# A change to a kernel

A Trainium2 kernel in raw Bass for eight cores. Each change is traced through the code before it is run; then its result is given, and at the end why.

## The inputs

From the reference program:

~~~python
kernel_name = 'mk_flamingo_gated_d1_seqx_r8_214b67'
~~~

The reference program's inputs, by name, type and shape, before any split over the cores:

~~~text
x: float32 [32, 64, 256]
ctx_2048: float32 [32, 64, 256]
g_xattn: float32 [1]
g_ffn: float32 [1]
L0_xattn_Wq: float32 [512, 64]
L0_xattn_Wkv: float32 [1024, 64]
L0_xattn_Wout: float32 [64, 512]
L0_xattn_bout: float32 [64]
L0_ffn_gate_w: float32 [8, 256]
L0_ffn_w1: float32 [8, 128, 256]
L0_ffn_w2: float32 [8, 256, 128]
L0_ffn_w3: float32 [8, 128, 256]
L0_ffn_ws1: float32 [128, 256]
L0_ffn_ws2: float32 [256, 128]
L0_ffn_ws3: float32 [128, 256]
~~~

## The kernel

This version passes the check below. Parts that the changes do not touch are left out, as marked.

~~~python
from contextlib import ExitStack
import numpy as np
import concourse.bass as bass
from concourse import mybir
F32 = mybir.dt.float32
F32R = mybir.dt.float32r
ALU = mybir.AluOpType
ACT = mybir.ActivationFunctionType
AX = mybir.AxisListType
CORES = 8
P = 128
B_ALL, C, N = 32, 64, 256
B = B_ALL // CORES
HEADS, DH = 8, 64
E_ROUTED, INTER = 8, 128
EXPERTS = E_ROUTED + 1
D = N
PAIRS = B // 2
TOK = B * C
JB = N // P
DB = D // P
EPS = 1e-5
LAG = 2
SECONDS_AFTER = {4: [0], 5: [1], 6: [2, 3], 7: [4], 8: [5, 6], 9: [7], 10: [8]}
SPLIT_AFTER = {4: [2], 5: [3, 4], 6: [5], 7: [6]}
ADDED_AFTER = {3: [0], 4: [1], 5: [2], 6: [3], 7: [4], 8: [5, 6]}
LATE = EXPERTS - 2
EARLY = 4
BUSY = {"start": 18, "products": 3, "keys": 2, "tokens": 1}
G_BUFS = LAG + 1
SPLIT_IN = {1: [0], 2: [1], 3: [2], 4: [3], 5: [4, 5], 6: [6], 7: []}
LOW_IN = {1: [], 2: [0, 1], 3: [], 4: [2, 3], 5: [4, 5], 6: [], 7: [6]}
AT_ONCE = 1
W_COLS = 2 * DB * INTER + D
UC = C + 1
K_ID, K_EARLIER = 0, P
K_GATE = K_EARLIER + E_ROUTED ** 2
K_BO = K_GATE + 2
K_ROUTE = K_BO + 1
K_COLS = K_ROUTE + DB * E_ROUTED
HALF = HEADS // 2
HALVES, DUOS = 2 * B, 4 * B
LAST = B - 1
TURNS = range(1, HALVES)
STEP = C // 2
MAX_ROWS = C + STEP + 1
COLS = 64
GROUPS = [(0, 1, 2), (3, 4, 5), (6, 7)]
LAST_GROUPS = [(0, 1), (2, 3), (4,), (5,), (6,), (7,)]
NG = len(GROUPS)
LAST_BANKS = NG * LAST + len(LAST_GROUPS) - 2
RING_PAIRS = 3
def uses_in(n):
    scores, maxima, keys = -n % RING_PAIRS, (1 - n) % RING_PAIRS, (2 - n) % RING_PAIRS
    other = [("Y", 0, keys)] if n == HALVES - 2 else []
    if n == 1:
        uses = [("S", 2 * n + 3, maxima), ("G", n + 2, keys), ("V", n - 1, keys), ("P", 2 * n + 1, scores), ("S", 2 * n + 4, maxima), ("M", n + 1, scores)]
    elif n == HALVES - 1:
        uses = [("P", 2 * n, scores), ("X", 0, maxima), ("P", 2 * n + 1, scores)]
    else:
        uses = [("P", 2 * n, scores), ("G", n + 2, keys), ("V", n - 1, keys), ("S", 2 * n + 3, maxima), ("M", n + 1, maxima if other else keys)]
        uses += [*other, ("S", 2 * n + 4, maxima), ("P", 2 * n + 1, scores)]
    many = {"P": DUOS, "S": 2 * HALVES, "G": HALVES, "V": 2 * LAST, "M": HALVES, "Y": 1, "X": 1}
    return [((use, i), pair) for use, i, pair in uses if i < many[use] and (use, i) not in HEAD]
HEAD = {("G", 0): 0, ("S", 0): 1, ("S", 1): 2, ("G", 1): 0, ("P", 0): 1, ("M", 0): 2, ("S", 2): 0, ("P", 1): 1, ("S", 3): 2,
        ("G", 2): 0, ("M", 1): 1, ("S", 4): 1, ("P", 2): 2}
PAIRS_USED = [*HEAD.items()] + [use for n in TURNS for use in uses_in(n)]
RING, PAIR_OF = [[used[k] for used in PAIRS_USED] for k in range(2)]
RING_AT = {use: n for n, use in enumerate(RING)}
EARLIER = [max((m for m in range(n) if PAIR_OF[m] == PAIR_OF[n]), default=None) for n in range(len(RING))]
def beside_keys(v):
    return ("G", v + 3) in RING_AT
def values_done(b, half):
    return 1 + (2 * (b - 1) + half + 1 if b > 0 else 0)
def groups_of(b):
    return GROUPS if b < LAST else LAST_GROUPS
def group_of(b, h):
    grp = [h in heads for heads in groups_of(b)].index(True)
    return groups_of(b)[grp], NG * b + grp
def normed(m):
    return m + 1 if m < NG * LAST else NG * LAST + LAST_GROUPS[m - NG * LAST][-1] + 1
def shape_constants():
    k = np.zeros((P, K_GATE), np.float32)
    k[:, K_ID:K_ID + P] = np.eye(P)
    k[:, K_EARLIER:K_GATE] = np.tri(E_ROUTED, k=-1).reshape(-1)
    return k
def need(eng, sem, value):
    if value > 0:
        eng.wait_ge(sem, value)
def build(nc, wqk, wvo, small, xc, xres, w_all, out):
    with ExitStack() as stack:
        def sb(name, shape, dt=F32):
            return stack.enter_context(nc.sbuf_tensor(name, shape, dt))
        def sem(name):
            return stack.enter_context(nc.semaphore(name))
        kst = sb("kst", [P, K_COLS])
        wqk_s = sb("wqk_s", [P, HEADS // 2, 2 * C])
        wvo_s = sb("wvo_s", [P, HEADS // 2, 2 * C])
        ident_r = sb("ident_r", [P, P], F32R)
        sel = sb("sel", [P, 2, P], F32R)
        mf = sb("mf", [P, HEADS // 2, C])
        mh = sb("mh", [P, HEADS // 2, C], F32R)
        ml = sb("ml", [P, HEADS // 2, C], F32R)
        nf = sb("nf", [P, HEADS, C])
        nh = sb("nh", [P, HEADS, C], F32R)
        nl = sb("nl", [P, HEADS, C], F32R)
        tg = sb("tg", [P, 2])
        tgb = sb("tgb", [P, 1])
        warm = sb("warm", [P, 1])
        euler = sb("euler", [P, PAIRS, E_ROUTED])
        minus_half = sb("minus_half", [P, B])
        eps = sb("eps", [P, B])
        w_raw = [sb(f"w_raw{e}", [P, W_COLS]) for e in range(EXPERTS)]
        w_hi = [sb(f"w_hi{e}", [P, W_COLS], F32R) for e in range(EXPERTS)]
        w_lo = [sb(f"w_lo{e}", [P, W_COLS], F32R) for e in range(EXPERTS)]
        xc_s = sb("xc_s", [P, B, 2, N])
        bn6 = sb("bn6", [P, B, 6])
        mv = sb("mv", [P, B, 2])
        ve = sb("ve", [P, B])
        rstd = sb("rstd", [P, B])
        xn = [sb(f"xn{b}", [P, N]) for b in range(B)]
        xh = [sb(f"xh{b}", [P, N], F32R) for b in range(B)]
        xl = [sb(f"xl{b}", [P, N], F32R) for b in range(B)]
        ch = [None] + [sb(f"ch{b}", [P, N], F32R) for b in range(1, B)]
        cl = [None] + [sb(f"cl{b}", [P, N], F32R) for b in range(1, B)]
        kh = [sb(f"kh{q}", [P, 2, N], F32R) for q in range(3)]
        kl = [sb(f"kl{q}", [P, 2, N], F32R) for q in range(3)]
        u = [sb(f"u{q}", [P, JB, HEADS, UC]) for q in range(2)]
        zeros = sb("zeros", [P, 1], F32R)
        nmax_first = sb("nmax_first", [P, JB, P], F32R)
        mx_first = sb("mx_first", [P, N], F32R)
        nmax = [sb(f"nmax{q}", [P, JB, P], F32R) for q in range(2)]
        mx = [sb(f"mx{q}", [P, N], F32R) for q in range(2)]
        ex = [sb(f"ex{q}", [P, 2, JB, N]) for q in range(4)]
        rz = sb("rz", [P, B, HEADS * JB])
        o = [sb(f"o{q}", [P, HEADS, JB, C]) for q in range(2)]
        acc = [sb(f"acc{t}", [P, JB, 2, C]) for t in range(PAIRS)]
        xr = sb("xr", [P, PAIRS, D])
        x1 = sb("x1", [P, PAIRS, D])
        bn6t = sb("bn6t", [P, PAIRS, 6])
        mvt = sb("mvt", [P, PAIRS, 2])
        vet = sb("vet", [P, PAIRS])
        rstdt = sb("rstdt", [P, PAIRS])
        tn = sb("tn", [P, PAIRS, D])
        xt = sb("xt", [P, DB, TOK])
        xth = sb("xth", [P, DB, TOK], F32R)
        xtl = sb("xtl", [P, DB, TOK], F32R)
        logit = sb("logit", [P, PAIRS, E_ROUTED])
        top = sb("top", [P, PAIRS])
        score = sb("score", [P, PAIRS, E_ROUTED])
        left = sb("left", [P, PAIRS, E_ROUTED])
        ties = sb("ties", [P, PAIRS, E_ROUTED, E_ROUTED])
        beats = sb("beats", [P, PAIRS, E_ROUTED, E_ROUTED])
        rank = sb("rank", [P, PAIRS, E_ROUTED])
        total = sb("total", [P, PAIRS])
        comb = sb("comb", [P, PAIRS, EXPERTS])
        hs = [sb(f"hs{q}", [P, TOK]) for q in range(2)]
        g = [sb(f"g{q}", [P, TOK]) for q in range(G_BUFS)]
        gh = [sb(f"gh{q}", [P, TOK], F32R) for q in range(G_BUFS)]
        gl = [sb(f"gl{q}", [P, TOK], F32R) for q in range(G_BUFS)]
        ys = [sb(f"ys{q}", [P, D]) for q in range(2)]
        ring_banks = stack.enter_context(nc.psum_tensor("ring_banks", [P, RING_PAIRS, 2, 512], F32))
        pa_banks = stack.enter_context(nc.psum_tensor("pa_banks", [P, 2, 512], F32))
        pa = [pa_banks[:, t, :] for t in range(2)]
        phu = [ring_banks[:, 2, 0, :], ring_banks[:, 2, 1, :], ring_banks[:, 0, 1, :], ring_banks[:, 1, 1, :]]
        def gate_of(e):
            return phu[e % len(phu)][:, 0:TOK]
        def up_of(e):
            return phu[(e + (e == EXPERTS - 1)) % len(phu)][:, TOK:2 * TOK]
        def hidden_of(e):
            return {LATE: phu[3][:, 0:TOK], EXPERTS - 1: phu[0][:, TOK:2 * TOK]}[e] if e >= LATE else g[e % G_BUFS][:, :]
        def by_tokens(e):
            return phu[e].rearrange("p (t m i) -> p t m i", t=PAIRS, i=INTER)
        def by_pairs(t):
            return t.rearrange("p (t i) -> p t i", t=PAIRS)
        def gate_and_up(e):
            return [by_tokens(e)[:, :, m, :] for m in range(2)] if e < EARLY else [by_pairs(gate_of(e)), by_pairs(up_of(e))]
        py = [pa, [ring_banks[:, q, 0, :] for q in range(2)]]
        def result_of(e, t):
            return (phu[2 + t] if e == LATE else py[t][min(e, LATE) % 2])[:, 0:D]
        mprod = ring_banks[:, 2, :, 0:HEADS // 4 * C].rearrange("p i (k c) -> p i k c", c=C)
        nprod = pa_banks[:, :, 0:HEADS // 2 * C].rearrange("p o (k c) -> p o k c", c=C)
# ... lines 183 to 255 left out
        ghi_done = sem("ghi_done")
        glo_done = sem("glo_done")
        glo_late = sem("glo_late")
        comb_done = sem("comb_done")
        y2_filled = [sem(f"y2_filled{t}") for t in range(PAIRS)]
        ys_done = sem("ys_done")
        y2_done = [sem(f"y2_done{t}") for t in range(PAIRS)]
        out_done = sem("out_done")
        def rows_of(g):
            return slice(C * g, C * g + C)
        def ring_of(use, i):
            return ring_banks[:, PAIR_OF[RING_AT[use, i]], :, :]
        def filled(eng, use, i):
            eng.wait_ge(ring_filled, RING_AT[use, i] + 1)
        def turned_rows(t):
            return ring_banks[:, 0, 1, 0:D].rearrange("p (d i) -> p d i", i=P) if t < PAIRS - 1 else pa_banks[:, 0:DB, 0:P]
        def by_duos(t):
            return t[:, :, :].rearrange("r (i p g) c -> r p i (g c)", p=2, g=2)
        def by_halves(t):
            return t.rearrange("r p (i g) c -> r p i (g c)", g=2)
        def w1_of(w, m, db):
            return w[:, (m * DB + db) * INTER:(m * DB + db + 1) * INTER]
        def w13_of(w, db):
            return w[:, 0:2 * DB * INTER].rearrange("p (m d i) -> p d m i", m=2, i=INTER)[:, db, :, :]
        def split_of(e):
            return (glo_early, e + 1) if e < EARLY else (glo_done, e - EARLY + 1) if e < LATE else (glo_late, e - LATE + 1)
        def w2_of(w):
            return w[:, 2 * DB * INTER:]
        def sums_bank(m):
            return ring_banks[:, m - LAST_BANKS, 0, :] if m >= LAST_BANKS else pa[m % 2]
        def group_units(t, heads):
            return t[:, 0:len(heads) * JB * UC].rearrange("p (k c) -> p k c", c=UC)
        def sums_of(t):
            return pa[1][:, N:2 * N] if t == PAIRS - 1 else ring_of("Y", t)[:, 0, 0:N]
        def logits_of(t):
            return ring_banks[:, 1, 0, E_ROUTED * t:E_ROUTED * (t + 1)]
        first_rows = ring_banks[0:MAX_ROWS, 0, :, N:N + JB * C]
        ZEROS = 3 + 2
        SEL = 1 + 4
# ... lines 295 to 317 left out
        def _(pe):
            def keep_busy(times, banks):
                for _ in range(times):
                    pe.matmul(banks[0:1, 0, 0:N], zeros[:, :], zeros[:, :].broadcast_to([P, N]), start=True, stop=True)
            def key_projections(i):
                pe.wait_ge(wqk_in[i], 16)
                for k in range(2 * i, 2 * i + 2):
                    for odd in range(2):
                        rows = rows_of(odd)
                        mm = pe.matmul(mprod[rows, i, k - 2 * i, :], wqk_s[rows, k, 0:C], wqk_s[rows, k, C:2 * C], start=True, stop=True)
                mm.then_inc(mprod_done, 1)
            def value_projections():
                pe.wait_ge(wvo_in, 16)
                for k in range(HEADS // 2):
                    for to in range(2):
                        for odd in range(2):
                            rows = rows_of(odd)
                            mm = pe.matmul(nprod[rows_of(to), odd, k, :], wvo_s[rows, k, 0:C], wvo_s[rows, k, C:2 * C], start=True, stop=True)
                mm.then_inc(nprod_done, 1)
# ... lines 337 to 385 left out
            def values_at_once():
                pe.wait_ge(nf_done, 1)
                for jb in range(JB):
                    rows = rows_of(jb)
                    mm = pe.matmul(pa[jb], xc_s[rows, 0, 1, P * jb:P * jb + P], nf[rows, :, :].rearrange("r h c -> r (h c)"), start=True, stop=True)
                mm.then_inc(first_values, 1)
# ... lines 392 to 406 left out
            def turned_maxima(out, of):
                for ib in range(JB):
                    for s in range(2):
                        rows = rows_of(s)
                        mm = pe.matmul(out[:, s, C * ib:C * ib + C], of[rows, ib, 0:MAX_ROWS], ident_r[rows, C * s:C * s + C], start=True, stop=True)
                return mm
            def max_rows(banks, m):
                pe.wait_ge(max_done, 2 * (m + 1))
                return turned_maxima(banks[0:MAX_ROWS, :, 0:JB * C], nmax[m % 2])
            def first_max_rows():
                pe.wait_ge(max_done, 1)
                pe.wait_ge(kh_done, 2)
                pe.wait_ge(consts_done, 1)
                pe.wait_ge(zero_done, ZEROS)
                turned_maxima(first_rows, nmax_first).then_inc(first_maxima, 1)
            def duo_products(banks, d):
                m, p = divmod(d, 2)
                b = m // 2
                pe.wait_ge(kl_done, m + 1)
                pe.wait_ge(xl_done, b + 1)
                for step, (w, moving) in enumerate(((kh, xh), (kl, xh), (kh, xl))):
                    for jb in range(JB):
                        for g in range(2):
                            rows = rows_of(g)
                            pe.matmul(banks[:, g, N * jb:N * jb + N], w[m % 3][rows, p, P * jb:P * jb + P], moving[b][rows, :],
                                      start=(step == 0 and jb == 0), stop=False)
            def duo_scores(banks, d):
# ... lines 434 to 436 left out
                if d == 0:
                    pe.wait_ge(sel_done, SEL)
                    pe.wait_ge(first_in, 1)
                else:
                    pe.wait_ge(mi_done, m + 1)
                rows_in = mx_first if d == 0 else mx[m % 2]
                for g in range(2):
                    rows = rows_of(g)
# ... lines 445 to 466 left out
            def turn_sums(banks, t):
                for p in range(2):
                    pe.wait_ge(acc_done[p], t + 1)
                for ib in range(JB):
                    mm = pe.transpose(sums_of(t)[:, P * ib:P * ib + P], acc[t][:, ib, :, :].rearrange("p b c -> p (b c)"), kst[:, K_ID:K_ID + P])
                return mm
            def residual_tokens(t):
                pe.wait_ge(xr_done, 1)
                pe.wait_ge(norm_done, normed(LAST_BANKS - 2))
                pe.matmul(sums_of(t), kst[:, K_ID:K_ID + P], xr[:, t, :], start=True, stop=False)
            def add_sums(t):
                pe.wait_ge(acc_done[0], t + 1)
                pe.wait_ge(norm_done, NG * LAST + HEADS)
                for ib in range(JB):
                    mm = pe.matmul(sums_of(t)[:, P * ib:P * ib + P], acc[t][:, ib, :, :].rearrange("p b c -> p (b c)"), kst[:, K_ID:K_ID + P],
                                   start=False, stop=(ib == JB - 1))
                return mm
            def turn_tokens(banks, t):
                for db in range(DB):
                    pe.wait_ge(tn_done, DB * t + db + 1)
                    mm = pe.transpose(turned_rows(t)[:, db, :], tn[:, t, P * db:P * db + P], kst[:, K_ID:K_ID + P])
                    if db < DB - 1:
                        mm.then_inc(turn_filled, 1)
                return mm
            def route(t):
                pe.wait_ge(xt_done, t + 1)
                for db in range(DB):
                    gate_t = kst[:, K_ROUTE + E_ROUTED * db:K_ROUTE + E_ROUTED * (db + 1)]
                    mm = pe.matmul(logits_of(t), xt[:, db, P * t:P * t + P], gate_t, start=(db == 0), stop=(db == DB - 1))
                return mm
# ... lines 497 to 500 left out
                    pe.wait_ge(xt_done, 1)
                for db in range(DB):
                    pe.wait_ge(xth_done, DB * t + db + 1)
                    pe.matmul(products, xth[:, db, cols], w13_of(w_hi[e], db), start=(db == 0), stop=False)
                    pe.matmul(products, xth[:, db, cols], w13_of(w_lo[e], db), start=False, stop=False)
                for db in range(DB):
                    pe.wait_ge(xtl_done, DB * t + db + 1)
                    mm = pe.matmul(products, xtl[:, db, cols], w13_of(w_hi[e], db), start=False, stop=(db == DB - 1))
                return mm
            def turn_hidden(e):
                pe.wait_ge(g_done, e + 1)
                for t in range(PAIRS):
                    mm = pe.transpose(phu[e][:, P * t:P * t + P], g[e % G_BUFS][:, P * t:P * t + P], kst[:, K_ID:K_ID + P])
                mm.then_inc(hidden_turned, 1)
            def first(e):
                pe.wait_ge(wl_done, e + 1)
                if e - len(phu) in range(EARLY):
                    pe.wait_ge(glo_early, e - len(phu) + 1)
                else:
                    need(pe, g_done, e - len(phu) + 1 + (e == EXPERTS - 1))
                for m, bank_ in enumerate((gate_of(e), up_of(e))):
                    for db in range(DB):
                        pe.matmul(bank_, w1_of(w_hi[e], m, db), xth[:, db, :], start=(db == 0), stop=False)
                        pe.matmul(bank_, w1_of(w_lo[e], m, db), xth[:, db, :], start=False, stop=False)
                    for db in range(DB):
                        mm = pe.matmul(bank_, w1_of(w_hi[e], m, db), xtl[:, db, :], start=False, stop=(db == DB - 1))
                    if e == EXPERTS - 1 and m == 0:
                        mm.then_inc(gate_filled, 1)
                mm.then_inc(hu_filled, 1)
            pe.wait_ge(nothing_done, 1)
            keep_busy(BUSY["start"], ring_of("G", 0))
            key_projections(0)
            ring("G", 0)
            key_projections(1)
            ring("S", 0)
            ring("S", 1)
            ring("G", 1)
            value_projections()
            first_max_rows()
            pe.wait_ge(max_done, 1)
            duo_products(ring_of("P", 0), 0)
            ring("P", 0)
            values_at_once()
            ring("M", 0)
            ring("S", 2)
            ring("P", 1)
            ring("S", 3)
            ring("G", 2)
            weighted(0)
            ring("M", 1)
            pe.wait_ge(max_done, 4)
            duo_products(ring_of("P", 2), 2)
            ring("S", 4)
            ring("P", 2)
            for n in TURNS:
                if n > 1:
                    ring("P", 2 * n)
                if n == 1:
                    ring("S", 2 * n + 3)
                    weighted(1)
                    ring("G", n + 2)
                    ring("V", n - 1)
                    ring("P", 2 * n + 1)
                    ring("S", 2 * n + 4)
                    weighted(2)
                    ring("M", n + 1)
                    continue
                ring("G", n + 2)
                ring("V", n - 1)
                ring("S", 2 * n + 3)
                weighted(2 * n - 1)
                if n < HALVES - 1:
                    weighted(2 * n)
                ring("M", n + 1)
                if n == HALVES - 2:
                    ring("Y", 0)
                if n == HALVES - 1:
                    ring("X", 0)
                ring("S", 2 * n + 4)
                ring("P", 2 * n + 1)
            weighted(DUOS - 2)
            weighted(DUOS - 1)
            residual_tokens(PAIRS - 1)
            hidden_by_tokens(0, 0)
            add_sums(PAIRS - 1).then_inc(ring_filled, 1)
            for e in range(1, EARLY - 1):
                hidden_by_tokens(e, 0)
            route(0)
            keep_busy(BUSY["tokens"], pa_banks)
            turn_tokens(None, PAIRS - 1).then_inc(ring_filled, 1)
            hidden_by_tokens(EARLY - 1, 0)
            def second(e):
                pe.wait_ge(*split_of(e))
                if e == 0:
                    pe.wait_ge(lg_done, 1)
                for t in range(PAIRS):
                    if e != LATE:
                        need(pe, (y2_done[0], ys_done)[t], min(e, LATE) - 1)
                    rows, y = slice(P * t, P * t + P), result_of(e, t)
                    pe.matmul(y, gh[e % G_BUFS][:, rows], w2_of(w_hi[e]), start=True, stop=False)
                    pe.matmul(y, gh[e % G_BUFS][:, rows], w2_of(w_lo[e]), start=False, stop=False)
                    mm = pe.matmul(y, gl[e % G_BUFS][:, rows], w2_of(w_hi[e]), start=False, stop=True)
                    mm.then_inc(y2_filled[t], 1)
            for e in range(EARLY):
                hidden_by_tokens(e, PAIRS - 1).then_inc(hu_filled, 1)
                if e == 0:
                    route(PAIRS - 1).then_inc(ring_filled, 1)
                if e >= LAG:
                    turn_hidden(e - LAG)
            for e in range(EARLY, EXPERTS + LAG):
                if e < EXPERTS:
                    first(e)
                for done in SECONDS_AFTER[e]:
                    second(done)
                if e - LAG < EARLY:
                    turn_hidden(e - LAG)
        @block.scalar
        def _(act):
            def context_high(b):
                act.wait_ge(*((xc1_in, 16) if b == 1 else (xc_in, 16)))
                act.activation(ch[b][:, :], xc_s[:, b, 1, :], ACT.Copy).then_inc(ch_done, 1)
            def key_weights(i):
                act.wait_ge(mprod_done, i + 1)
                act.activation(mf[:, 2 * i:2 * i + 2, :], mprod[:, i, :, :], ACT.Copy).then_inc(mf_done, 1)
            def value_weights():
                act.wait_ge(nprod_done, 1)
                act.activation(by_duos(nf), by_halves(nprod), ACT.Copy).then_inc(nf_done, 1)
            def keys_high(m):
                if not 0 <= m < HALVES:
                    return
                if m >= 3:
                    filled(act, "V", m - 3)
                else:
                    filled(act, "G", m)
                act.activation(kh[m % 3][:, :, :], ring_of("G", m)[:, :, 0:N], ACT.Copy).then_inc(kh_done, 1)
            def max_in(m):
                if not 0 <= m < HALVES:
                    return
                filled(act, "M", m)
                if m < 2:
                    act.wait_ge(mz_done, m + 2)
                act.activation(mx[m % 2][0:MAX_ROWS, :].rearrange("r (b s i) -> r b s i", s=2, i=C),
                               ring_of("M", m)[0:MAX_ROWS, :, 0:JB * C].rearrange("r s (b i) -> r b s i", i=C), ACT.Copy).then_inc(mi_done, 1)
            def first_max_in():
                act.wait_ge(first_maxima, 1)
                act.wait_ge(mz_done, 1)
                act.activation(mx_first[0:MAX_ROWS, :].rearrange("r (b s i) -> r b s i", s=2, i=C),
                               first_rows.rearrange("r s (b i) -> r b s i", i=C), ACT.Copy).then_inc(first_in, 1)
            def expo(d):
                if not 0 <= d < DUOS:
                    return
                filled(act, "P", d)
                need(act, av_filled, 2 * (d - 4) + 2)
                act.activation(ex[d % 4][:, :, :, :].rearrange("j g b i -> j g (b i)"), ring_of("P", d), ACT.Exp).then_inc(exp_done, 1)
            def first_values_out():
                act.wait_ge(first_values, 1)
                act.wait_ge(tanh_done, 1)
                act.activation(u[0][:, :, :, 0:C], pa_banks[:, :, :].rearrange("p b (h c) -> p b h c", c=C), ACT.Copy, scale=tg[:, 0:1]).then_inc(u_done, 1)
            def half_values_out(v):
                if v >= 2 * LAST:
                    return
                b, half = v // 2 + 1, v % 2
                filled(act, "V", v)
                need(act, av_filled, HEADS * (b - 1))
                act.activation(u[b % 2][:, :, HALF * half:HALF * (half + 1), 0:C],
                               ring_of("V", v)[:, :, N:2 * N].rearrange("p b (h c) -> p b h c", c=C), ACT.Copy, scale=tg[:, 0:1]).then_inc(u_done, 1)
            def weights_high(e):
                act.wait_ge(w_in[e], 16)
                act.activation(w_hi[e][:, :], w_raw[e][:, :], ACT.Copy).then_inc(wh_done, 1)
            def turned_high(t):
                if t < PAIRS - 1:
                    filled(act, "X", t)
                    act.activation(xth[:, :, P * t:P * t + P], turned_rows(t), ACT.Copy).then_inc(xth_done, DB)
                    return
                for db in range(DB):
                    act.wait_ge(*((turn_filled, (DB - 1) * t + db + 1) if db < DB - 1 else (ring_filled, len(RING) + 2)))
                    act.activation(xth[:, db, P * t:P * t + P], turned_rows(t)[:, db, :], ACT.Copy).then_inc(xth_done, 1)
            def turned(t):
                act.wait_ge(xtl_done, DB * (t + 1))
                act.activation(xt[:, :, P * t:P * t + P], turned_rows(t), ACT.Copy).then_inc(xt_done, 1)
            act.dma_start(xc_s[:, 0, 0, :], xc[:, 0, 0, :]).then_inc(x0_in, 16)
            act.dma_start(xc_s[:, 0, 1, :], xc[:, 0, 1, :]).then_inc(c0_in, 16)
            key_weights(0)
            keys_high(0)
            key_weights(1)
            act.wait_ge(mf_done, 2)
            act.activation(mh[:, :, :], mf[:, :, :], ACT.Copy).then_inc(mh_done, 1)
            keys_high(1)
            value_weights()
            first_max_in()
            act.wait_ge(small_in, 16)
            act.activation(tg[:, :], kst[:, K_GATE:K_GATE + 2], ACT.Tanh).then_inc(tanh_done, 1)
            expo(0)
            max_in(0)
            context_high(1)
            first_values_out()
            expo(1)
            keys_high(2)
            max_in(1)
            act.wait_ge(nf_done, 1)
            act.activation(nh[:, :, :], nf[:, :, :], ACT.Copy).then_inc(nh_done, 1)
            for n in TURNS:
                expo(2 * n)
                half_values_out(n - 1)
                keys_high(n + 2)
                if n % 2 and (n + 3) // 2 < B:
                    context_high((n + 3) // 2)
                if n == 1:
                    expo(2 * n + 1)
                    max_in(n + 1)
                    weights_high(0)
                    continue
                for e in SPLIT_IN[n]:
                    weights_high(e)
                max_in(n + 1)
                if n == HALVES - 1:
                    turned_high(0)
                expo(2 * n + 1)
            turned(0)
            for e in range(HALVES - 1, EXPERTS):
                weights_high(e)
            act.activation(warm[:, :], tg[:, 0:1], ACT.Silu).then_inc(table_done, 1)
            act.wait_ge(bnt_done, PAIRS)
            act.activation(x1[:, PAIRS - 1, :], sums_of(PAIRS - 1), ACT.Copy).then_inc(res_done, 1)
            turned_high(PAIRS - 1)
            turned(PAIRS - 1)
            def silu(e):
                act.wait_ge(*((hu_filled, e + 1) if e < EXPERTS - 1 else (gate_filled, 1)))
                need(act, g_done, e - 1)
                act.activation(by_pairs(hs[e % 2][:, :]), gate_and_up(e)[0], ACT.Silu).then_inc(silu_done, 1)
            def hidden_high(e):
                act.wait_ge(*((hidden_turned, e + 1) if e < EARLY else (g_done, e + 1)))
                need(act, y2_filled[1], e - G_BUFS + 1)
                act.activation(gh[e % G_BUFS][:, :], phu[e][:, 0:TOK] if e < EARLY else hidden_of(e), ACT.Copy).then_inc(ghi_done, 1)
            def result_out(e):
                act.wait_ge(y2_filled[1], e + 1)
                act.wait_ge(comb_done, 1)
                need(act, y2_done[1], e - 1)
                act.activation(ys[e % 2][:, :], result_of(e, 1), ACT.Copy, scale=comb[:, 1, e:e + 1]).then_inc(ys_done, 1)
            for e in range(EARLY):
                silu(e)
                if e == LAG:
                    hidden_high(0)
            hidden_high(1)
            for e in range(EARLY, EXPERTS - 1):
                silu(e)
                for done in SPLIT_AFTER[e]:
                    hidden_high(done)
                result_out(e - EARLY)
            result_out(EXPERTS - 1 - EARLY)
            hidden_high(EXPERTS - 2)
            silu(EXPERTS - 1)
            result_out(EXPERTS - LAG - 2)
            hidden_high(EXPERTS - 1)
            result_out(EXPERTS - LAG - 1)
        @block.vector
        def _(dve):
            for t in (nmax_first, *nmax):
                dve.memset(t[:, :, :].bitcast(F32), 0.0).then_inc(zero_done, 1)
            for q in range(2):
                dve.memset(u[q][:, :, :, C:UC], 1.0).then_inc(zero_done, 1)
            def stats(b):
                dve.wait_ge(*((x0_in, 16) if b == 0 else (xc1_in, 16) if b == 1 else (xc_in, 16)))
                dve.bn_stats(bn6[:, b, :], xc_s[:, b, 0, :]).then_inc(bn_done, 1)
            def aggregate(b):
                dve.wait_ge(bn_done, b + 1)
                dve.bn_aggr(mv[:, b, :], bn6[:, b, :]).then_inc(stats_done, 1)
            def norm_high(b):
                dve.wait_ge(rstd_done, min(b + 1, 3))
                dve.tensor_scalar(xh[b][:, :], xc_s[:, b, 0, :], mv[:, b, 0:1], rstd[:, b:b + 1], ALU.subtract, ALU.mult).then_inc(xh_done, 1)
            def norm_full(b):
                dve.tensor_scalar(xn[b][:, :], xc_s[:, b, 0, :], mv[:, b, 0:1], rstd[:, b:b + 1], ALU.subtract, ALU.mult).then_inc(xn_done, 1)
            def keys_low(m):
                if not 0 <= m < HALVES:
                    return
                if m == 1:
                    dve.wait_ge(first_in, 1)
                dve.wait_ge(kh_done, m + 1)
                dve.tensor_tensor(kl[m % 3][:, :, :], ring_of("G", m)[:, :, 0:N], kh[m % 3][:, :, :].bitcast(F32), ALU.subtract).then_inc(kl_done, 1)
            def maxima(s):
                if not 0 <= s < 2 * HALVES:
                    return
                m, p = divmod(s, 2)
                filled(dve, "S", s)
                to = nmax_first if s == 0 else nmax[m % 2]
                columns = to[:, :, :].rearrange("i b (g p c) -> i g b p c", p=2, c=STEP)[:, :, :, p, 0]
                dve.tensor_reduce(columns, ring_of("S", s).rearrange("i g (b j) -> i g b j", j=N), AX.X, ALU.max, negate=True).then_inc(max_done, 1)
            def denominators(b, grp):
                heads, m = groups_of(b)[grp], NG * b + grp
                dve.wait_ge(av_filled, HEADS * b + heads[-1] + 1)
                at = JB * heads[0]
                dve.reciprocal(rz[:, b, at:at + JB * len(heads)], group_units(sums_bank(m), heads)[:, :, C]).then_inc(rz_done, 1)
            def divide(b, grp):
                heads, m = GROUPS[grp], NG * b + grp
                dve.wait_ge(rz_done, m + 1)
                need(dve, acc_done[b % 2], b // 2)
                units, at = JB * len(heads), JB * heads[0]
                dve.tensor_tensor(o[b % 2].rearrange("p h b c -> p (h b) c")[:, at:at + units, :], group_units(sums_bank(m), heads)[:, :, 0:C],
                                  rz[:, b, at:at + units].unsqueeze(2).broadcast_to([P, units, C]), ALU.mult).then_inc(norm_done, 1)
            def divide_and_add(grp):
                heads, m = groups_of(LAST)[grp], NG * LAST + grp
                dve.wait_ge(rz_done, m + 1)
                for h in heads:
                    need(dve, norm_done, NG * LAST + h if h > 0 else 0)
                    for ib in range(JB):
                        unit, at = JB * heads.index(h) + ib, JB * h + ib
                        total, part, rest = acc[LAST // 2][:, ib, LAST % 2, :], group_units(sums_bank(m), heads)[:, unit, 0:C], rz[:, LAST, at:at + 1]
                        if h == 0:
                            ins = dve.tensor_scalar(total, part, rest, None, ALU.mult)
                        else:
                            ins = dve.scalar_tensor_tensor(out=total, in0=part, scalar=rest, in1=total, op0=ALU.mult, op1=ALU.add)
                    ins.then_inc(norm_done, 1)
            def normalized(d):
                if not 0 <= d < DUOS:
                    return
                b, k = divmod(d, 4)
                if b < LAST:
                    if k > 0:
                        denominators(b, k - 1)
                        divide(b, k - 1)
                else:
                    for grp, heads in enumerate(LAST_GROUPS):
                        if heads[-1] // 2 == k:
                            denominators(b, grp)
                            divide_and_add(grp)
            def residual(t):
                filled(dve, "Y", t)
                dve.wait_ge(xr_done, 1)
                dve.tensor_tensor(x1[:, t, :], sums_of(t), xr[:, t, :], ALU.add).then_inc(res_done, 1)
            def token_stats(t):
                if t < PAIRS - 1:
                    dve.wait_ge(res_done, t + 1)
                else:
                    dve.wait_ge(ring_filled, len(RING) + 1)
                dve.bn_stats(bn6t[:, t, :], x1[:, t, :] if t < PAIRS - 1 else sums_of(t)).then_inc(bnt_done, 1)
                dve.wait_ge(bnt_done, t + 1)
                dve.bn_aggr(mvt[:, t, :], bn6t[:, t, :]).then_inc(statt_done, 1)
            def token_norm(t):
                dve.wait_ge(res_done, t + 1)
                dve.wait_ge(rstdt_done, t + 1)
                for db in range(DB):
                    cols = slice(P * db, P * db + P)
                    dve.tensor_scalar(tn[:, t, cols], x1[:, t, cols], mvt[:, t, 0:1], rstdt[:, t:t + 1], ALU.subtract, ALU.mult).then_inc(tn_done, 1)
            def turned_low(t):
                cols = slice(P * t, P * t + P)
                if t < PAIRS - 1:
                    dve.wait_ge(xth_done, DB * (t + 1))
                    dve.tensor_tensor(xtl[:, :, cols], turned_rows(t), xth[:, :, cols].bitcast(F32), ALU.subtract).then_inc(xtl_done, DB)
                    return
                for db in range(DB):
                    dve.wait_ge(xth_done, DB * t + db + 1)
                    dve.tensor_tensor(xtl[:, db, cols], turned_rows(t)[:, db, :], xth[:, db, cols].bitcast(F32), ALU.subtract).then_inc(xtl_done, 1)
            def logits_out():
                dve.wait_ge(ring_filled, len(RING) + 3)
                dve.tensor_copy(logit[:, :, :].rearrange("p t e -> p (t e)"), ring_banks[:, 1, 0, 0:PAIRS * E_ROUTED]).then_inc(lg_done, 1)
# ... lines 856 to 908 left out
            def hidden_up(e):
                dve.wait_ge(silu_done, e + 1)
                if e == EXPERTS - 1:
                    dve.wait_ge(hu_filled, e + 1)
                if e >= G_BUFS:
                    dve.wait_ge(*split_of(e - G_BUFS))
                dve.tensor_tensor(by_pairs(hidden_of(e)), by_pairs(hs[e % 2][:, :]), gate_and_up(e)[1], ALU.mult).then_inc(g_done, 1)
            def hidden_low_early(e):
                dve.wait_ge(ghi_done, e + 1)
                dve.tensor_tensor(gl[e % G_BUFS][:, :], phu[e][:, 0:TOK], gh[e % G_BUFS][:, :].bitcast(F32), ALU.subtract).then_inc(glo_early, 1)
            def add_expert(e, t):
                dve.wait_ge(y2_filled[t], e + 1)
                need(dve, y2_done[t], e)
                dve.scalar_tensor_tensor(out=x1[:, t, :], in0=result_of(e, t), scalar=comb[:, t, e:e + 1], in1=x1[:, t, :],
                                         op0=ALU.mult, op1=ALU.add).then_inc(y2_done[t], 1)
            def over_experts(t):
                return t[:, :].unsqueeze(2).broadcast_to([P, PAIRS, E_ROUTED])
            def hidden_low_late(e):
                dve.wait_ge(ghi_done, e + 1)
                dve.tensor_tensor(gl[e % G_BUFS][:, :], hidden_of(e), gh[e % G_BUFS][:, :].bitcast(F32), ALU.subtract).then_inc(glo_late, 1)
            hidden_up(0)
            logits_out()
# ... lines 931 to 974 left out
            for e in range(LATE, EXPERTS):
                add_expert(e, 0)
            for e in range(LATE, EXPERTS):
                add_expert(e, 1)
        @block.gpsimd
        def _(pool):
            pool.memset(zeros[:, :].bitcast(F32), 0.0).then_inc(nothing_done, 1)
            pool.memset(minus_half[:, :], -0.5).then_inc(ve_done, 1)
            pool.memset(eps[:, :], EPS).then_inc(ve_done, 1)
            pool.memset(euler[:, :, :], float(np.e)).then_inc(euler_done, 1)
            for t in (mx_first, *mx):
                pool.memset(t[:, :].bitcast(F32), 0.0).then_inc(mz_done, 1)
            pool.memset(sel[:, :, :].bitcast(F32), 0.0).then_inc(sel_done, 1)
            pool.wait_ge(sel_done, 1)
            for r in range(4):
                pool.memset(sel[STEP * r:STEP * r + 1, r % 2, :].bitcast(F32), 1.0).then_inc(sel_done, 1)
            pool.wait_ge(sel_done, SEL)
            pool.wait_ge(ve_done, 2)
            def rstd_of(bs, at):
                pool.wait_ge(stats_done, bs.stop)
                pool.tensor_tensor(ve[:, bs], mv[:, bs, 1], eps[:, bs], ALU.add).then_inc(ve_done, 1)
                pool.wait_ge(ve_done, at + 2)
                pool.tensor_tensor(rstd[:, bs], ve[:, bs], minus_half[:, bs], ALU.pow).then_inc(rstd_done, 1)
            def context_low(b):
                pool.wait_ge(ch_done, b)
                pool.tensor_tensor(cl[b][:, :], xc_s[:, b, 1, :], ch[b][:, :].bitcast(F32), ALU.subtract).then_inc(cl_done, 1)
            def x_low(b):
                pool.wait_ge(xn_done, b + 1)
                pool.wait_ge(xh_done, b + 1)
                pool.tensor_tensor(xl[b][:, :], xn[b][:, :], xh[b][:, :].bitcast(F32), ALU.subtract).then_inc(xl_done, 1)
            def weights_low(e):
                pool.wait_ge(wh_done, e + 1)
                pool.tensor_tensor(w_lo[e][:, :], w_raw[e][:, :], w_hi[e][:, :].bitcast(F32), ALU.subtract).then_inc(wl_done, 1)
            def add_first_heads(b):
                pool.wait_ge(norm_done, NG * b + 2)
                s = o[b % 2].rearrange("p h b c -> p h (b c)")
                pool.tensor_tensor(s[:, 0:3, :], s[:, 0:3, :], s[:, 3:6, :], ALU.add).then_inc(add_done, 1)
                pool.wait_ge(add_done, 2 * b + 1)
                pool.tensor_tensor(s[:, 0, :], s[:, 0, :], s[:, 2, :], ALU.add).then_inc(add_done, 1)
            def add_last_heads(b):
                pool.wait_ge(norm_done, NG * (b + 1))
                pool.wait_ge(add_done, 2 * (b + 1))
                pool.tensor_tensor(o[b % 2][:, 0:2, :, :], o[b % 2][:, 0:2, :, :], o[b % 2][:, HEADS - 2:HEADS, :, :], ALU.add).then_inc(two_done, 1)
                pool.wait_ge(two_done, b + 1)
                pool.tensor_tensor(acc[b // 2][:, :, b % 2, :], o[b % 2][:, 0, :, :], o[b % 2][:, 1, :, :], ALU.add).then_inc(acc_done[b % 2], 1)
            def residual_x():
                pool.wait_ge(xr_in, 16)
                pool.wait_ge(tg_done, 1)
                pool.tensor_tensor(xr[:, :, :].rearrange("p t d -> p (t d)"), xr[:, :, :].rearrange("p t d -> p (t d)"),
                                   tgb[:, :].broadcast_to([P, PAIRS * D]), ALU.add).then_inc(xr_done, 1)
            def token_rstd(t):
                pool.wait_ge(statt_done, t + 1)
                pool.tensor_tensor(vet[:, t:t + 1], mvt[:, t, 1:2], eps[:, 0:1], ALU.add).then_inc(vet_done, 1)
                pool.wait_ge(vet_done, t + 1)
                pool.tensor_tensor(rstdt[:, t:t + 1], vet[:, t:t + 1], minus_half[:, 0:1], ALU.pow).then_inc(rstdt_done, 1)
            rstd_of(slice(0, 1), 1)
            x_low(0)
            pool.wait_ge(small_in, 16)
            pool.tensor_scalar(ident_r[:, :], kst[:, K_ID:K_ID + P], 1.0, None, ALU.mult).then_inc(consts_done, 1)
            pool.wait_ge(mh_done, 1)
            pool.tensor_tensor(ml[:, :, :], mf[:, :, :], mh[:, :, :].bitcast(F32), ALU.subtract).then_inc(ml_done, 1)
            context_low(1)
            rstd_of(slice(1, 2), 2)
            pool.wait_ge(rstd_done, 2)
            pool.tensor_scalar(xn[1][:, :], xc_s[:, 1, 0, :], mv[:, 1, 0:1], rstd[:, 1:2], ALU.subtract, ALU.mult).then_inc(xn_done, 1)
            x_low(1)
            pool.wait_ge(nh_done, 1)
            pool.tensor_tensor(nl[:, :, :], nf[:, :, :], nh[:, :, :].bitcast(F32), ALU.subtract).then_inc(nl_done, 1)
            for n in TURNS:
                if n == 5:
                    residual_x()
                if n % 2 and (n + 3) // 2 < B:
                    context_low((n + 3) // 2)
                if n % 2 == 0 and n // 2 + 1 < B:
                    x_low(n // 2 + 1)
                if n == 1:
                    rstd_of(slice(2, B), 3)
                if n == HALVES - 1:
                    pool.wait_ge(tn_done, DB)
                for e in LOW_IN[n][:1]:
                    weights_low(e)
                if n % 2 and n < HALVES - 1:
                    add_first_heads(n // 2)
                if n % 2 == 0:
                    add_last_heads(n // 2 - 1)
                if n == HALVES - 2:
                    token_rstd(0)
                for e in LOW_IN[n][1:]:
                    weights_low(e)
            weights_low(LATE)
            token_rstd(PAIRS - 1)
            pool.wait_ge(tn_done, DB * PAIRS)
            weights_low(EXPERTS - 1)
            def hidden_low(e):
                pool.wait_ge(ghi_done, e + 1)
                need(pool, y2_filled[1], e - G_BUFS + 1)
                pool.tensor_tensor(gl[e % G_BUFS][:, :], g[e % G_BUFS][:, :], gh[e % G_BUFS][:, :].bitcast(F32), ALU.subtract).then_inc(glo_done, 1)
            def add_result(e):
                pool.wait_ge(ys_done, e + 1)
                need(pool, y2_done[1], e)
                pool.tensor_tensor(x1[:, 1, :], x1[:, 1, :], ys[e % 2][:, :], ALU.add).then_inc(y2_done[1], 1)
            pool.wait_ge(left_done, 1)
            pool.wait_ge(euler_done, 1)
            pool.tensor_tensor(score[:, :, :], euler[:, :, :], left[:, :, :], ALU.pow).then_inc(rexp_done, 1)
            for e in range(EARLY, EXPERTS - 1):
                add_result(e - EARLY)
                if e < LATE:
                    hidden_low(e)
            for e in range(EXPERTS - 1 - EARLY, LATE):
                add_result(e)
def kernel(**inputs):
    from concourse import bacc
    from concourse.bass_utils import run_bass_kernel_spmd
    def get(name):
        return np.ascontiguousarray(inputs[name])
    def by_pairs(w):
        return w.reshape(HEADS // 2, P, C).transpose(1, 0, 2)
    wq, wkv, wo = get("L0_xattn_Wq"), get("L0_xattn_Wkv"), get("L0_xattn_Wout")
    wk, wv, wo_t = by_pairs(wkv[:HEADS * DH]), by_pairs(wkv[HEADS * DH:]), by_pairs(wo.T)
    w1 = np.concatenate([get("L0_ffn_ws1")[None], get("L0_ffn_w1")])
    w3 = np.concatenate([get("L0_ffn_ws3")[None], get("L0_ffn_w3")])
    w2 = np.concatenate([get("L0_ffn_ws2")[None], get("L0_ffn_w2")])
    w13_t = np.stack([w1, w3], axis=1).reshape(EXPERTS, 2, INTER, DB, P).transpose(0, 4, 1, 3, 2).reshape(EXPERTS, P, -1)
    gates = np.concatenate([get("g_xattn"), get("g_ffn")])
    bout = get("L0_xattn_bout")
    gate_t = get("L0_ffn_gate_w").T.reshape(DB, P, E_ROUTED).transpose(1, 0, 2).reshape(P, -1)
    shared = {
        "wqk": np.concatenate([wk, by_pairs(wq)], axis=2), "wvo": np.concatenate([wv, wo_t], axis=2),
        "small": np.concatenate([shape_constants(), np.tile(gates, (P, 1)), np.concatenate([bout, bout])[:, None], gate_t], axis=1),
        "w_all": np.concatenate([w13_t, w2.transpose(0, 2, 1)], axis=2),
    }
    x, ctx = get("x"), get("ctx_2048")
    def of_core(core):
        xs, cs = (t[B * core:B * core + B].transpose(1, 0, 2) for t in (x, ctx))
        rows = np.stack([xs, cs], axis=2)
        tokens = x[B * core:B * core + B].reshape(PAIRS, P, N).transpose(1, 0, 2)
        own = {"xc": np.concatenate([rows, rows]), "xres": tokens}
        return {f"in_{k}": np.ascontiguousarray(a) for k, a in (shared | own).items()}
    arrays = [of_core(core) for core in range(CORES)]
    nc = bacc.Bacc("TRN2", target_bir_lowering=False, num_devices=CORES)
    names = ("wqk", "wvo", "small", "xc", "xres", "w_all")
    args = [nc.dram_tensor(f"in_{k}", arrays[0][f"in_{k}"].shape, F32, kind="ExternalInput").ap() for k in names]
    out = nc.dram_tensor("out", (P, PAIRS, N), F32, kind="ExternalOutput").ap()
    build(nc, *args, out)
    r = run_bass_kernel_spmd(nc, arrays, core_ids=list(range(CORES)))
    return np.concatenate([r.results[c]["out"].transpose(1, 0, 2).reshape(B, C, N) for c in range(CORES)])
~~~

## The check

Each version is built for the chip and then run in the instruction-level simulator with its race detector on. The run must end, and the outputs must be finite and agree with the reference within bounds. A version can fail by a data race, a semaphore race, a deadlock, NaN or inf, wrong values, a read of memory that it has not written, or a refusal by the build. The simulator fills memory that was never written with NaN and refuses most reads of bytes that still belong to an earlier tile.

## Change 1, to the kernel above

~~~diff
--- before.py
+++ after.py
@@ -25,6 +25,7 @@
 SPLIT_AFTER = {4: [2], 5: [3, 4], 6: [5], 7: [6]}
 ADDED_AFTER = {3: [0], 4: [1], 5: [2], 6: [3], 7: [4], 8: [5, 6]}
 LATE = EXPERTS - 2
+SECOND_HALF_FIRST = (4, 5, 6)
 EARLY = 4
 BUSY = {"start": 18, "products": 3, "keys": 2, "tokens": 1}
 G_BUFS = LAG + 1
@@ -79,6 +80,8 @@
     return groups_of(b)[grp], NG * b + grp
 def normed(m):
     return m + 1 if m < NG * LAST else NG * LAST + LAST_GROUPS[m - NG * LAST][-1] + 1
+def last_half(e):
+    return 0 if e in SECOND_HALF_FIRST else 1
 def shape_constants():
     k = np.zeros((P, K_GATE), np.float32)
     k[:, K_ID:K_ID + P] = np.eye(P)
@@ -593,7 +596,7 @@
                 pe.wait_ge(*split_of(e))
                 if e == 0:
                     pe.wait_ge(lg_done, 1)
-                for t in range(PAIRS):
+                for t in (reversed(range(PAIRS)) if e in SECOND_HALF_FIRST else range(PAIRS)):
                     if e != LATE:
                         need(pe, (y2_done[0], ys_done)[t], min(e, LATE) - 1)
                     rows, y = slice(P * t, P * t + P), result_of(e, t)
@@ -730,7 +733,7 @@
                 act.activation(by_pairs(hs[e % 2][:, :]), gate_and_up(e)[0], ACT.Silu).then_inc(silu_done, 1)
             def hidden_high(e):
                 act.wait_ge(*((hidden_turned, e + 1) if e < EARLY else (g_done, e + 1)))
-                need(act, y2_filled[1], e - G_BUFS + 1)
+                need(act, y2_filled[last_half(e - G_BUFS)], e - G_BUFS + 1)
                 act.activation(gh[e % G_BUFS][:, :], phu[e][:, 0:TOK] if e < EARLY else hidden_of(e), ACT.Copy).then_inc(ghi_done, 1)
             def result_out(e):
                 act.wait_ge(y2_filled[1], e + 1)
@@ -1067,7 +1070,7 @@
             weights_low(EXPERTS - 1)
             def hidden_low(e):
                 pool.wait_ge(ghi_done, e + 1)
-                need(pool, y2_filled[1], e - G_BUFS + 1)
+                need(pool, y2_filled[last_half(e - G_BUFS)], e - G_BUFS + 1)
                 pool.tensor_tensor(gl[e % G_BUFS][:, :], g[e % G_BUFS][:, :], gh[e % G_BUFS][:, :].bitcast(F32), ALU.subtract).then_inc(glo_done, 1)
             def add_result(e):
                 pool.wait_ge(ys_done, e + 1)
~~~

### Trace

1. The diff, hunk by hunk.
 - Hunk 1 adds the constant `SECOND_HALF_FIRST = (4, 5, 6)`.
 - Hunk 2 adds `last_half(e)`, an index 0 or 1 into `y2_filled`.
 - Hunk 3 changes the order of the two halves in `second(e)` on the PE: banks `pa[e % 2]` and `ring_banks[:, e % 2, 0]`, semaphores `y2_filled`, `y2_done[0]`, `ys_done`.
 - Hunk 4 changes the wait before `hidden_high` writes `gh[e % 3]`.
 - Hunk 5 changes the wait before `hidden_low` writes `gl[e % 3]`.

2. Values. EXPERTS = 9, LATE = 7, G_BUFS = 3. `last_half` gives 0 for 4, 5, 6 and 1 for everything else, negatives included. For those negatives `need` skips a value of zero or less. Experts 0 to 3, 7 and 8 keep t = 0, 1; experts 4 to 6 run t = 1, 0.

3. Can `gh` be overwritten while a matmul still reads it?
 - `hidden_high(3)` to `hidden_high(6)` wait on `y2_filled[1]` at 1 to 4, for experts 0 to 3, whose last half is 1.
 - `hidden_high(7)` writes `gh[1]`, last read by `second(4)`. It waits for `y2_filled[0]` >= 5, the fifth increment, made by expert 4 at t = 0, now its last half.
 - `hidden_high(8)` writes `gh[2]` and waits for `y2_filled[0]` >= 6, expert 5's last half.
 - The Trainium skill's TensorE page says matmuls start and complete in program order, so the last half's increment covers the other half.

4. And `gl`? `hidden_low` runs for 4, 5, 6 only, waiting on experts 1, 2, 3 with index 1, so hunk 5 changes no value. `hidden_low_late(7)` and `(8)` write `gl[1]` and `gl[2]` with only `ghi_done` >= 8 or 9. Those increments come from `hidden_high(7)` and `(8)`, which already waited for both halves of experts 4 and 5. Ordered.

5. Are the result banks protected in the new order? The wait travels with t. Expert 4, t = 1 writes `ring_banks[:, 0, 0]` after `ys_done` >= 3 (`result_out(2)` read it). Then t = 0 writes `pa[0]` after `y2_done[0]` >= 3 (`add_expert(2, 0)`). Expert 6 needs `ys_done` >= 5, then `y2_done[0]` >= 5: the readers of expert 4. Expert 8 writes bank index 1 after 6 and 6, the readers of expert 5. Expert 7 writes `phu[2]` and `phu[3]` behind `glo_late` >= 1; its order is unchanged.

6. Do consumers assume that half 1 implies half 0? `add_expert(e, t)` waits on `y2_filled[t]`, and `result_out(e)` reads only half 1 behind `y2_filled[1]`. `add_result` reads `ys` behind `ys_done`. Neither needs the other half.

7. Could putting t = 1 first close a cycle? The ACT order is silu 4, high 2, out 0; silu 5, high 3, 4, out 1; silu 6, high 5, out 2; silu 7, high 6, out 3; out 4, high 7, silu 8, out 5, high 8, out 6.
 - PE: first 6, seconds 2 and 3, first 7, second 4, first 8, seconds 5 and 6.
 - Second 4, t = 1 needs out 2; before it stand silu 6 (first 6) and high 5 (second 2). Reachable.
 - Second 5, t = 1 needs out 3: silu 7 (first 7), high 6 (second 3), `y2_done[1]` >= 2. Reachable.
 - Second 6, t = 1 needs out 4: `y2_filled[1]` >= 5 from second 4 and `y2_done[1]` >= 3 from `add_result(2)`, fed by out 2. Reachable.
 - High 7 needs second 4, t = 0, so `add_expert(2, 0)`; high 8 needs second 5, t = 0, so `add_expert(3, 0)`. By `ADDED_AFTER` these belong to DVE steps 5 and 6; the DVE loop itself is left out. Neither depends on high 7 or 8 by its printed waits.
 - `add_expert(4, 0)` to `(6, 0)` now also stand behind out 2, out 3 and out 4. None of those outs needs a half 0 of the same expert, so no printed edge closes a loop.

8. Semaphores: every `y2_filled[0]` increment comes from the PE in order, exactly one per expert, so 5 and 6 each have one meaning. `y2_done[1]` keeps its order: Pool for 0 to 6, then the DVE behind `need(dve, y2_done[t], e)`.

9. The operands, start and stop flags and sum order within each half are unchanged, and x1 accumulates per half by expert. Values should be identical.

10. The riskiest new access is `hidden_high(7)` writing `gh[1]` after the reversed expert 4; `need(act, y2_filled[last_half(e - G_BUFS)], e - G_BUFS + 1)` closes it at `y2_filled[0]` >= 5, and `hidden_low_late` inherits that order. The unseen DVE loop leaves slight doubt. The forecast is a pass.

Verdict before the run: it passes the check (chance of passing: 94 in 100).

### Result

The version passed the check.

## Why change 1 passed

A near version failed with a data race:

~~~text
RaceCondition: Single-core race (core 0)
WRITE(gh1) without proper synchronization with prior op READ(gh1) which is PE instruction #852, but this WRITE is only synchronized with PE instructions through #850.
Prior Instruction I-1243 :  PE Matmult out=[dt.float32@pa_banks_set:[[1024, 128], [1, 256]]] in=[dt.float32r@w_lo4_set+512:[[768, 128], [1, 256]], dt.float32r@gh1_set:[[256, 128], [1, 128]]] start_tensor_calc=False stop_tensor_calc=False tile_size=(128, 128) tile_position=(0, 0) 
[cut]
~~~

From that version to this one:

~~~diff
--- before.py
+++ after.py
@@ -81,4 +81,6 @@
 def normed(m):
     return m + 1 if m < NG * LAST else NG * LAST + LAST_GROUPS[m - NG * LAST][-1] + 1
+def last_half(e):
+    return 0 if e in SECOND_HALF_FIRST else 1
 def shape_constants():
     k = np.zeros((P, K_GATE), np.float32)
@@ -732,5 +734,5 @@
             def hidden_high(e):
                 act.wait_ge(*((hidden_turned, e + 1) if e < EARLY else (g_done, e + 1)))
-                need(act, y2_filled[1], e - G_BUFS + 1)
+                need(act, y2_filled[last_half(e - G_BUFS)], e - G_BUFS + 1)
                 act.activation(gh[e % G_BUFS][:, :], phu[e][:, 0:TOK] if e < EARLY else hidden_of(e), ACT.Copy).then_inc(ghi_done, 1)
             def result_out(e):
@@ -1069,5 +1071,5 @@
             def hidden_low(e):
                 pool.wait_ge(ghi_done, e + 1)
-                need(pool, y2_filled[1], e - G_BUFS + 1)
+                need(pool, y2_filled[last_half(e - G_BUFS)], e - G_BUFS + 1)
                 pool.tensor_tensor(gl[e % G_BUFS][:, :], g[e % G_BUFS][:, :], gh[e % G_BUFS][:, :].bitcast(F32), ALU.subtract).then_inc(glo_done, 1)
             def add_result(e):
~~~

The tightest place is the overwrite of `gh[1]` by `hidden_high(7)`. Experts 4, 5 and 6 now run t = 1 first, so the `y2_filled[1]` increment of expert 4 can come before its t = 0 matmuls have run, two of which still have to read `gh[1]` (the third reads `gl[1]`).

In this version `last_half(4)` is 0, so `need(act, y2_filled[last_half(e - G_BUFS)], e - G_BUFS + 1)` waits for `y2_filled[0]` >= 5. That increment sits on the last matmul that expert 4 issues. `hidden_high(8)` likewise waits for `y2_filled[0]` >= 6, from expert 5. The rule that a last matmul's increment covers earlier ones is from the Trainium skill's TensorE page: matmuls start and complete in program order.

The near version waited on `y2_filled[1]`. Its message names a WRITE of `gh1` ordered only through PE #850, against the READ by #852: a matmul from `w_lo4` into `pa_banks` at offset 0, with `gh1` at offset 0. That is expert 4, t = 0, second of three. #850 is then likely the t = 1 matmul that carries the increment. The message prints only the reader's instruction; that the writer is `hidden_high(7)` follows from the code.

The changed line in `hidden_low` decides nothing: it runs only for e = 4, 5, 6, and `last_half` of 1, 2, 3 is 1.

On a chip. No chip run of this version is shown, and a pass in the simulator leaves that open.

The trace in hindsight. The forecast was right. Step 3 decided it, by naming `y2_filled[0]` >= 5 and >= 6 as the waits before `gh[1]` and `gh[2]` are rewritten; the near version's message confirms that hazard on `gh1`.

The recount agrees on the waits of steps 3, 5 and 6, on the ACT and PE orders, and on `hidden_low` being unaffected.

Step 7 leaned on `ADDED_AFTER` for the DVE loop, which is left out. The pass settles that doubt: the simulated run ended, with no deadlock. Expert 5's hazard on `gh[2]` under the old wait follows from the code; the printed message shows only `gh1`.

To carry over. When the order of two halves that share an operand buffer is reversed for some iterations, check that each wait guarding the buffer's rewrite covers the half issued last, directly or through another wait, choosing that half by the iteration that read the buffer and not by the one that writes it.
